# A change to a kernel

A Trainium2 kernel in raw Bass. Each change is traced through the code before it is run; then its result is given, and at the end why.

## The inputs

From the reference program:

~~~python
kernel_name = 'mk_adaln_ffn_d1_seqx_r8_f6dec9'
~~~

The reference program's inputs, by name, type and shape:

~~~text
x: float32 [128, 32, 256]
cond_1024: float32 [128, 128]
L0_cond_W3: float32 [128, 256]
L0_cond_b3: float32 [256]
L0_cond_W2: float32 [256, 256]
L0_cond_b2: float32 [256]
L0_ffn_gate_weight: float32 [64, 256]
L0_ffn_inv_mapping: int32 [8, 8]
L0_ffn_mask_up_W: float32 [8, 256, 8]
L0_ffn_gate_W: float32 [8, 176, 256]
L0_ffn_gate_qa: float32 [8, 8, 8, 256]
L0_ffn_gate_qb: float32 [8, 8, 176, 8]
L0_ffn_gate_scale: float32 [8, 176]
L0_ffn_up_W: float32 [8, 176, 256]
L0_ffn_up_qa: float32 [8, 8, 8, 256]
L0_ffn_up_qb: float32 [8, 8, 176, 8]
L0_ffn_up_scale: float32 [8, 176]
L0_ffn_down_W: float32 [8, 256, 176]
L0_ffn_down_qa: float32 [8, 8, 8, 176]
L0_ffn_down_qb: float32 [8, 8, 256, 8]
L0_ffn_down_scale: float32 [8, 256]
L0_ffn_sh_gate_W: float32 [352, 256]
L0_ffn_sh_up_W: float32 [352, 256]
L0_ffn_sh_down_W: float32 [256, 352]
~~~

## The kernel

This version passes the check below. Parts that the changes do not touch are left out, as marked.

~~~python
from contextlib import ExitStack, nullcontext
import concourse.bass as bass
from concourse import mybir
F32 = mybir.dt.float32
F32R = mybir.dt.float32r
I32 = mybir.dt.int32
ALU = mybir.AluOpType
ACT = mybir.ActivationFunctionType
AX = mybir.AxisListType.X
P = 128
BATCH, SEQ, H, COND = 128, 32, 256, 128
TOKENS = BATCH * SEQ
CH = 512
NCH = TOKENS // CH
CB = CH // SEQ
TT = CH // P
KH = H // P
E, F, K, R, TOPK = 64, 8, 8, 8, 6
KR = K * R
I = 176
TAIL = I - P
CW = KR + TAIL
ISH = 2 * I
SB = [(0, P), (P, P), (2 * P, ISH - 2 * P)]
XA, XGA, XC, XUB, XW = 0, P, 2 * P, 2 * P + CW, 3 * P + CW
QB = KH * XW
QGA, QGC, QUC, QUB = QB, QB + P, QB + P + CW, QB + P + 2 * CW
QW = 2 * P + 2 * CW
DN = QB + QW
SPLIT = DN + 2 * H
PIECES = NCH - 2
PW = -(-SPLIT // (2 * PIECES)) * 2
SPLITW = PW * PIECES
ADR = SPLITW
MU = ADR + 2 * KR
RAWW = MU + KH * P
BW2, BGW, BSG, BSD = 0, KH * H, KH * H + KH * E, KH * H + KH * E + KH * 2 * ISH
BOOT = BSD + 3 * H
CONSTS = P + 3
NEG = -1.0e9
GONE = -3.0e38
ABSENT = 3.0e38
class Unit:
    def __init__(self, e, c, k, p, w):
        self.e, self.c, self.k, self.p, self.w = e, c, k, p, w
        self.now, self.last, self.same = k + 1, k + p, k
def steps(eng):
    def unit(i, t, j=0):
        return Unit(i * 2 + t // NCH, j * 2 + t % NCH, i * NCH + (j + t // 2), t % 2, (t // NCH) % 2)
    yield None, unit(0, 0), unit(0, 1), (0, None), None
    pairs = F // 2
    with eng.Fori(0, pairs) as i:
        for t0 in (0, NCH):
            with eng.Fori(0, (NCH - 2) // 2) as j:
                for t in (t0 + 1, t0 + 2):
                    yield unit(i, t - 1, j), unit(i, t, j), unit(i, t + 1, j), (t, j), i < pairs - 1
            for t in (t0 + NCH - 1, t0 + NCH):
                yield unit(i, t - 1), unit(i, t), unit(i, t + 1), (t, None), i < pairs - 1
def build(nc, xT, condT, W3, vecs, consts, inv, boot, raw_d, scale_d, outT):
    soft_d = nc.dram_tensor("soft_scratch", (NCH * (E + F), CH), F32, kind="Internal").ap()
    packed_d = nc.dram_tensor("packed_scratch", (NCH * 3 * E, CH), F32, kind="Internal").ap()
    with ExitStack() as ctx:
        def sb(name, cols, dt=F32):
            return ctx.enter_context(nc.sbuf_tensor(name, [P, cols], dt))
        def carve(arena, sizes):
            out, at = [], 0
            for n in sizes:
                out.append(arena[:, at:at + n])
                at += n
            assert at <= arena.shape[1], (at, arena.shape)
            return out
        y = sb("y", KH * TOKENS)[:, :].rearrange("p (k t) -> p k t", k=KH)
        hs = sb("h_split", 2 * KH * TOKENS, F32R)[:, :].rearrange("p (s k t) -> p s k t", s=2, k=KH)
# ... lines 74 to 77 left out
        raw = sb("raw", RAWW)
# ... lines 79 to 81 left out
        eye, lomask, rowno = cst[:, 0:P], cst[:, P:P + 1], cst[:, P + 1:P + 3]
        onehot = sb("onehot", 2 * E)
        vec = sb("vectors", 2 * KH)
        b3s, b2s = vec[:, 0:KH], vec[:, KH:2 * KH]
        tail2 = sb("tail_hi_lo", CH, F32R)
        RA = sb("arena_r", 16 * CH + 2 * SPLITW, F32R)
        FA = sb("arena_f", 13 * CH)
        used = 2 * KH * CH + CH + 5 * TT * E + TT * (E + F) + TT * E + 2 * CH + TT * 8 + 2 * TT + 2 * TT * F + KH * CB
        LEFT = 13 * CH - used - CH
        (W2s, GWs, SGs, SDs, xcs, hSs, sfs) = carve(
            RA, [2 * KH * H, KH * 2 * E, 2 * KH * 2 * ISH, 2 * 3 * H, 2 * KH * CH, 3 * 2 * CH, 2 * CH])
        W2s = W2s.rearrange("p (s k m) -> p s k m", s=2, k=KH)
        GWs = GWs.rearrange("p (k m) -> p k m", k=KH)
        SGs = SGs.rearrange("p (s k m) -> p s k m", s=2, k=KH)
        SDs = SDs.rearrange("p (s b m) -> p s b m", s=2, b=3)
        xcs = xcs.rearrange("p (s k t) -> p s k t", s=2, k=KH)
        hSs = hSs.rearrange("p (b s t) -> p b s t", b=3, s=2)
        sfs = sfs.rearrange("p (s t) -> p s t", s=2)
        (xc_, hf_, RLs, lg, ex, rep, wsel, z, st, wTs, sS, mS, top, sm, rs, gm, gs, vs, _, sTs) = carve(
            FA, [KH * CH, KH * CH, CH, TT * E, TT * E, TT * E, TT * E, TT * E, TT * (E + F), TT * E, CH, CH,
                 TT * 8, TT, TT, TT * F, TT * F, KH * CB, LEFT, CH])
        xc = xc_.rearrange("p (k t) -> p k t", k=KH)
        hf = hf_.rearrange("p (k t) -> p k t", k=KH)
        lg, ex, rep, wsel, z, st, top = (v.rearrange("p (j e) -> p j e", j=TT)
                                         for v in (lg, ex, rep, wsel, z, st, top))
        W3s, cTs, invs = xc_[:, 0:H], xc_[:, H:H + BATCH], z[:, 0, :].bitcast(I32)
        invf, invn = ex[:, 0, :], ex[:, 1, :]
        SDraw = hf_[:, 0:3 * H]
        r2 = carve(RA, [CH] * 16 + [2 * SPLITW])
        Vg, Vu, Xg, Xu, Ahi, Alo, Rhi, Rlo = (r2[2 * n:2 * n + 2] for n in range(8))
        Wt = [W_even[:, :].rearrange("p (s m) -> p s m", s=2), r2[16].rearrange("p (s m) -> p s m", s=2)]
        f2 = carve(FA, [CH] * 13)
        wexp, wdn, scl = (f2[2 * n:2 * n + 2] for n in range(3))
        ap, sA, sC, mA, mC, adc, adp = f2[6:13]
        PS = ctx.enter_context(nc.psum_tensor("ps", [P, 8, CH], F32))
        pC, pA, pB, pG, pad, pa = (PS[:, n, :] for n in range(6))
        pY = PS[:, 6:8, :]
        APK = slice(P - 32, P - 32 + 3 * K)
        TAILS = slice(KR, CW)
        def sem(name):
            return ctx.enter_context(nc.semaphore(name))
        def sems(names):
            return [sem(n) for n in names.split()]
        def pairs(names):
            return [[sem(n + "_even"), sem(n + "_odd")] for n in names.split()]
        (consts_in, x_in, boot_in, sd_in, raw_in, soft_out, y_out) = sems(
            "consts_in x_in boot_in sd_in raw_in soft_out y_out")
        (inv_f, inv_n, inv_w, inv_c, onehot_ok, q_mm, q_ok, boot_hi, w2_lo, boot_lo) = sems(
            "inv_f inv_n inv_w inv_c onehot_ok q_mm q_ok boot_hi w2_lo boot_lo")
        (vsum_ok, xsum_ok, xc_ok, xc_hi, xc_lo, h_mm, hf_ok, h_hi, h_lo, rl_mm, rl_cp, tl_mm, lg_ok) = sems(
            "vsum_ok xsum_ok xc_ok xc_hi xc_lo h_mm hf_ok h_hi h_lo rl_mm rl_cp tl_mm lg_ok")
        (top_ok, absent_ok, rep_ok, dl_ok, ex_ok, sm_ok, rs_ok, wsel_ok, wn_ok, wT_mm, wT_cp, fl_mm) = sems(
            "top_ok absent_ok rep_ok dl_ok ex_ok sm_ok rs_ok wsel_ok wn_ok wT_mm wT_cp fl_mm")
        (z_neg, z_all, tot_ok, gm_ok, z_sub, z_exp, gs_ok, gr_ok, soft_ok, sT_mm, sT_cp, s_hi, s_lo) = sems(
            "z_neg z_all tot_ok gm_ok z_sub z_exp gs_ok gr_ok soft_ok sT_mm sT_cp s_hi s_lo")
        (sg_mm, s_sil, s_mul, s_ahi, s_alo, sy_mm, sy_add) = sems("sg_mm s_sil s_mul s_ahi s_alo sy_mm sy_add")
# ... lines 138 to 145 left out
        def f32(v):
            return v.bitcast(F32)
        def when(eng, t, steps_, cond):
            return eng.If(cond) if t in steps_ else nullcontext()
        def real(e):
            if isinstance(e, int):
                return e
            return nc.s_assert_within(e, 0, F - 1, skip_runtime_bounds_check_because="left out in the last pair")
        def chunks(eng, body):
            body(0, True, False)
            with eng.Fori(1, NCH - 1) as c:
                body(c, False, False)
            body(NCH - 1, False, True)
        block = ctx.enter_context(nc.Block())
        @block.sync
        def _(sp):
            sp.dma_start(y[:, :, 0:CH], xT[:, :, 0:CH]).then_inc(x_in, 16)
            sp.dma_start(raw[:, 0:BSD], boot[:, 0:BSD]).then_inc(boot_in, 16)
            sp.dma_start(SDraw, boot[:, BSD:BOOT]).then_inc(sd_in, 16)
            with sp.Fori(1, NCH) as c:
                sp.wait_ge(x_in, c * 16)
                sp.dma_start(y[:, :, bass.ds(c * CH, CH)], xT[:, :, bass.ds(c * CH, CH)]).then_inc(x_in, 16)
            def load_split(e):
                e = real(e)
                sp.dma_start(raw[:, 0:SPLITW], raw_d[bass.ds(e * P, P), 0:SPLITW]).then_inc(raw_in, 16)
                row = scale_d[bass.ds(e, 1), :]
                sp.dma_start(scb[:, :], bass.AP(row.tensor, row.offset, [[0, P], [1, QW + H]])).then_inc(raw_in, 16)
            def load_rest(e):
                sp.dma_start(raw[:, ADR:RAWW], raw_d[bass.ds(real(e) * P, P), ADR:RAWW]).then_inc(raw_in, 16)
            sp.wait_ge(boot_hi, 4)
            sp.wait_ge(w2_lo, 1)
            sp.wait_ge(boot_lo, 3)
            load_split(0)
            load_rest(0)
            def store(c):
                sp.wait_ge(sT_cp, c + 1)
                sp.dma_start(soft_d[bass.ds(c * (E + F), E + F), :], sTs[0:E + F, :]).then_inc(soft_out, 16)
                sp.wait_ge(s_hi, c + 1)
                sp.dma_start(packed_d[bass.ds(c * 3 * E, E), :], f32(sfs[0:E, 0, :])).then_inc(soft_out, 16)
                sp.dma_start(packed_d[bass.ds(c * 3 * E + 2 * E, E), :], f32(sfs[0:E, 0, :])).then_inc(soft_out, 16)
                sp.wait_ge(s_lo, c + 1)
                sp.dma_start(packed_d[bass.ds(c * 3 * E + E, E), :], f32(sfs[0:E, 1, :])).then_inc(soft_out, 16)
            def next_split(e):
                sp.wait_ge(piece_hi, e * PIECES)
                sp.wait_ge(piece_lo, e * PIECES)
                sp.wait_ge(g_mm, e)
                load_split(e)
            def next_rest(e):
                sp.wait_ge(adw_hi, e)
                sp.wait_ge(adw_lo, e)
                load_rest(e)
# ... lines 197 to 221 left out
            for prev, cur, nxt, (t, _j), more in steps(sp):
                if prev is None:
                    sp.wait_ge(soft_out, 64 * (NCH - 2))
                    sp.wait_ge(sg_mm, 3 * NCH)
                    sp.wait_ge(wn_ok, NCH)
# ... lines 227 to 230 left out
                    store(NCH - 1)
                    sp.wait_ge(soft_out, 64 * NCH)
                    continue
                with when(sp, t, (15, 16), more):
# ... lines 235 to 241 left out
            with sp.Fori(0, NCH // 2) as c:
                for p in (0, 1):
                    sp.wait_ge(y_add[p], c + ((F - 1) * NCH // 2 + 1))
                    sp.dma_start(outT[:, :, bass.ds((c * 2 + p) * CH, CH)], y[:, :, bass.ds((c * 2 + p) * CH, CH)]
                                 ).then_inc(y_out, 16)
            sp.wait_ge(y_out, 16 * NCH)
        @block.tensor
        def _(pe):
            def product(out, parts, first=True, last=True):
                for n, (lhsT, rhs) in enumerate(parts):
                    mm = pe.matmul(out, lhsT, rhs, start=first and n == 0, stop=last and n == len(parts) - 1)
                return mm
            def three(w_hi, w_lo, v_hi, v_lo):
                return [(w_hi, v_hi), (w_lo, v_hi), (w_hi, v_lo)]
            pe.wait_ge(consts_in, 16 * 5)
            for m in range(KH):
                mm = product(PS[:, 2, m * BATCH:(m + 1) * BATCH], [(W3s[:, m * P:(m + 1) * P], cTs)])
            mm.then_inc(q_mm, 1)
            def h_products(c):
                pe.wait_ge(xc_hi, c + 1)
                pe.wait_ge(xc_lo, c + 1)
                pe.wait_ge(hf_ok, c)
                for m in range(KH):
                    ms = slice(m * P, (m + 1) * P)
                    mm = product(PS[:, m, :], [x for k in range(KH) for x in
                                               three(W2s[:, 0, k, ms], W2s[:, 1, k, ms], xcs[:, 0, k, :], xcs[:, 1, k, :])])
                mm.then_inc(h_mm, 1)
            def h_of(c):
                return [[hs[:, s, k, bass.ds(c * CH, CH)] for k in range(KH)] for s in (0, 1)]
            pe.wait_ge(boot_hi, 1)
            pe.wait_ge(w2_lo, 1)
            pe.wait_ge(onehot_ok, 1)
            h_products(0)
            pe.wait_ge(boot_hi, 4)
            pe.wait_ge(boot_lo, 3)
            def shared_up(c, b):
                at, n = SB[b]
                hh, hl = h_of(c)
                pe.wait_ge(s_mul, c * 3 + b)
                for g in (0, 1):
                    ms = slice(2 * at + g * n, 2 * at + (g + 1) * n)
                    mm = product(PS[0:n, 4 + g, :], [x for k in range(KH) for x in
                                                     three(SGs[:, 0, k, ms], SGs[:, 1, k, ms], hh[k], hl[k])])
                mm.then_inc(sg_mm, 1)
            def shared_down(c, b):
                n = SB[b][1]
                pe.wait_ge(s_ahi, c * 3 + b + 1)
                pe.wait_ge(s_alo, c * 3 + b + 1)
                if b == 0:
                    pe.wait_ge(sy_add, c)
                for m in range(KH):
                    ms = slice(m * P, (m + 1) * P)
                    mm = product(PS[:, 6 + m, :], three(SDs[0:n, 0, b, ms], SDs[0:n, 1, b, ms],
                                                        hSs[0:n, b, 0, :], hSs[0:n, b, 1, :]),
                                 first=b == 0, last=b == 2)
                mm.then_inc(sy_mm, 1)
            def gather(c):
                pe.wait_ge(wT_cp, c + 1)
                for j in range(TT // 2):
                    mm = product(PS[:, 3, (TT // 2 + j) * P:(TT // 2 + j + 1) * P],
                                 [(wTs[:, j * P:(j + 1) * P], onehot[:, :])])
                mm.then_inc(fl_mm, 1)
            def groups_to_rows(c):
                pe.wait_ge(soft_ok, c + 1)
                pe.wait_ge(tot_ok, c + 1)
                for j in range(TT):
                    mm = pe.transpose(PS[0:E + F, 2, j * P:(j + 1) * P], st[:, j, :], eye)
                mm.then_inc(sT_mm, 1)
            def g_products(e, bank):
                pe.wait_ge(raw_in, e * 48 + 48)
                pe.wait_ge(a3_ok, e)
                pe.wait_ge(g3g_ok, e)
                pe.wait_ge(g3u_ok, e)
                product(bank[:, 0:XW], [(raw[:, MU + k * P:MU + (k + 1) * P], raw[:, k * XW:(k + 1) * XW])
                                        for k in range(KH)]).then_inc(g_mm, 1)
# ... lines 317 to 352 left out
            def w(n, s, at, width=P, rows=slice(0, P)):
                return Wt[n.w][rows, s, at:at + width]
            def from_h(n, at, width=P):
                hh, hl = h_of(n.c)
                return [x for k in range(KH) for x in
                        three(w(n, 0, k * XW + at, width), w(n, 1, k * XW + at, width), hh[k], hl[k])]
            def adapters_in(n, fresh):
                if fresh:
                    pe.wait_ge(piece_hi, n.e * PIECES + PIECES)
                    pe.wait_ge(piece_lo, n.e * PIECES + PIECES)
                    pe.wait_ge(a3_ok, n.e + 1)
                pe.wait_ge(ap_ok[1 - n.p], n.last)
                product(pa, from_h(n, XA), last=False)
                pe.wait_ge(pka_in[n.p], n.same * 16 + 16)
                product(pa, [(A3[APK, n.w, :], Xg[n.p][APK, :])], first=False).then_inc(a_mm[n.p], 1)
            def down_adapter(n, fresh):
                if fresh:
                    pe.wait_ge(adw_hi, n.e + 1)
                    pe.wait_ge(adw_lo, n.e + 1)
                pe.wait_ge(hiA[n.p], n.now)
                pe.wait_ge(loA[n.p], n.now)
                pe.wait_ge(thiC[n.p], n.now)
                pe.wait_ge(tloC[n.p], n.now)
                pe.wait_ge(ad_sum[1 - n.p], n.last)
                product(pad, [(ADt[0:CW, n.w, 1, :], tail2[0:CW, :]),
                              (ADt[:, n.w, 0, :], Ahi[n.p]), (ADt[:, n.w, 0, :], Alo[n.p])]).then_inc(ad_mm[n.p], 1)
            def gate_up(n, fresh, between=None):
                packed = slice(0, KR + 3 * K)
                if fresh:
                    pe.wait_ge(g3g_ok, n.e + 1)
                    pe.wait_ge(g3u_ok, n.e + 1)
                pe.wait_ge(mulC[1 - n.p], n.last)
                product(pC[0:CW, :], from_h(n, XC, CW), last=False)
                pe.wait_ge(vg_hi[n.p], n.now)
                pe.wait_ge(vg_lo[n.p], n.now)
                pe.wait_ge(xg_hi[n.p], n.now)
                pe.wait_ge(vu_hi[n.p], n.now)
                pe.wait_ge(vu_lo[n.p], n.now)
                pe.wait_ge(xu_hi[n.p], n.now)
                pe.wait_ge(pk_in[n.p], n.same * 32 + 32)
                up = slice(KR, P)
                product(pC[0:CW, :], [
                    (w(n, 0, QGC, CW), Vg[n.p]), (w(n, 1, QGC, CW, packed), Xg[n.p][packed, :]),
                    (w(n, 0, QUC, CW), Vu[n.p]), (w(n, 1, QUC, CW, up), Xu[n.p][up, :])],
                    first=False).then_inc(gC_mm[n.p], 1)
                if between:
                    between()
                pe.wait_ge(silA[1 - n.p], n.last)
                product(pA, from_h(n, XGA) + [(w(n, 0, QGA), Vg[n.p]), (w(n, 1, QGA, P, packed), Xg[n.p][packed, :])]
                        ).then_inc(gA_mm[n.p], 1)
                pe.wait_ge(mulA[1 - n.p], n.last)
                product(pB, from_h(n, XUB) + [(w(n, 0, QUB), Vu[n.p]), (w(n, 1, QUB), Xu[n.p])]
                        ).then_inc(gB_mm[n.p], 1)
            def down(n):
                pe.wait_ge(hiC[n.p], n.now)
                pe.wait_ge(loC[n.p], n.now)
                pe.wait_ge(ad_hi[n.p], n.now)
                pe.wait_ge(ad_lo[n.p], n.now)
                pe.wait_ge(y_add[1 - n.p], n.last)
                r = slice(0, CW)
                for m in range(KH):
                    dA, dR = DN + m * P, DN + H + m * P
                    mm = product(pY[:, m, :], three(w(n, 0, dA), w(n, 1, dA), Ahi[n.p], Alo[n.p]) +
                                 three(w(n, 0, dR, P, r), w(n, 1, dR, P, r), Rhi[n.p][r, :], Rlo[n.p][r, :]))
                mm.then_inc(y_mm[n.p], 1)
            def last_groups():
                groups_to_rows(NCH - 1)
                pe.wait_ge(sT_cp, NCH)
            for prev, cur, nxt, (t, _j), more in steps(pe):
                if prev is None:
                    pe.wait_ge(s_mul, 3 * NCH)
                    adapters_in(cur, True)
                    gather(NCH - 1)
                    shared_down(NCH - 1, 2)
                    adapters_in(nxt, False)
                    gate_up(cur, True, between=last_groups)
                    pe.wait_ge(z_all, NCH)
                    pe.wait_ge(tot_ok, NCH)
                    g_products(1, pG)
                    continue
                with when(pe, t, (15, 16), more):
                    adapters_in(nxt, t in (7, 15))
                down_adapter(prev, t in (1, 9))
                with when(pe, t, (16,), more):
                    gate_up(cur, t in (8, 16))
                down(prev)
                if t in (8, 16):
                    with pe.If(more):
                        g_products(cur.e + 1, pG)
        @block.scalar
        def _(act):
            def copy(out, in_):
                return act.activation(out, in_, ACT.Copy)
            act.dma_start(W3s, W3).then_inc(consts_in, 16)
            act.dma_start(cTs, condT).then_inc(consts_in, 16)
            act.dma_start(vec[:, :], vecs).then_inc(consts_in, 16)
            act.dma_start(cst[:, :], consts).then_inc(consts_in, 16)
            act.dma_start(invs, bass.AP(inv.tensor, 0, [[0, P], [1, E]])).then_inc(consts_in, 16)
            act.wait_ge(boot_in, 16)
            copy(W2s[:, 0].rearrange("p k m -> p (k m)"), raw[:, BW2:BGW]).then_inc(boot_hi, 1)
            copy(GWs[:, :, 0:E], raw[:, BGW:BSG].rearrange("p (k m) -> p k m", k=KH)).then_inc(boot_hi, 1)
            copy(SGs[:, 0].rearrange("p k m -> p (k m)"), raw[:, BSG:BSD]).then_inc(boot_hi, 1)
            def condition_high(c):
                act.wait_ge(xc_ok, c + 1)
                act.wait_ge(h_mm, c)
                copy(xcs[:, 0], xc).then_inc(xc_hi, 1)
            def h_high(c):
                act.wait_ge(h_mm, c + 1)
                act.wait_ge(h_hi, c)
                act.wait_ge(h_lo, c)
                for m in range(KH):
                    last = act.activation(hf[:, m, :], PS[:, m, :], ACT.Relu, bias=b2s[:, m:m + 1])
                last.then_inc(hf_ok, 1)
                act.wait_ge(hf_ok, c + 1)
                copy(hs[:, 0, :, bass.ds(c * CH, CH)], hf).then_inc(h_hi, 1)
            condition_high(0)
            act.wait_ge(sd_in, 16)
            copy(SDs[:, 0].rearrange("p b m -> p (b m)"), SDraw).then_inc(boot_hi, 1)
            act.wait_ge(boot_hi, 4)
            act.wait_ge(boot_lo, 3)
            h_high(0)
            def shared_silu(c, b):
                n = SB[b][1]
                act.wait_ge(sg_mm, c * 3 + b + 1)
                act.wait_ge(s_mul, c * 3 + b)
                act.activation(sS[0:n, :], PS[0:n, 4, :], ACT.Silu).then_inc(s_sil, 1)
            def shared_high(c, b, first):
                n = SB[b][1]
                act.wait_ge(s_mul, c * 3 + b + 1)
                if not first:
                    act.wait_ge(sy_mm, c * 3 + b - 2)
                copy(hSs[0:n, b, 0, :], mS[0:n, :]).then_inc(s_ahi, 1)
            def routed_rows(c):
                act.wait_ge(wT_mm, c + 1)
                act.wait_ge(fl_mm, c)
                copy(wTs, PS[:, 3, 0:TT * E]).then_inc(wT_cp, 1)
            def groups_exp(c):
                act.wait_ge(z_sub, c + 1)
                act.activation(z, z, ACT.Exp).then_inc(z_exp, 1)
            def group_rows(c):
                act.wait_ge(sT_mm, c + 1)
                act.wait_ge(soft_out, c * 64)
                act.wait_ge(s_lo, c)
                copy(sTs[0:E + F, :], PS[0:E + F, 2, :]).then_inc(sT_cp, 1)
            def group_rows_high(c):
                act.wait_ge(sT_cp, c + 1)
                copy(sfs[0:E, 0, :], sTs[0:E, :]).then_inc(s_hi, 1)
            def g_high(e, bank=pG):
                act.wait_ge(g_mm, e + 1)
                act.wait_ge(a3_ok, e)
                act.wait_ge(g3g_ok, e)
                act.wait_ge(g3u_ok, e)
                copy(Gh[:, :], bank[:, 0:XW]).then_inc(g_hi, 1)
            def phase1(c, first, last):
                act.wait_ge(rl_mm, c + 1)
                act.wait_ge(tl_mm, c)
                copy(RLs, PS[:, 2, :]).then_inc(rl_cp, 1)
                if not first:
                    routed_rows(c - 1)
# ... lines 512 to 533 left out
            def adapters_high(n):
                g, u = slice(0, KR), slice(KR, P)
                act.wait_ge(ap_ok[n.p], n.now)
                act.wait_ge(gB_mm[n.p], n.same)
                copy(Vg[n.p][g, :], ap[g, :]).then_inc(vg_hi[n.p], 1)
                copy(Vu[n.p][u, :], ap[u, :]).then_inc(vu_hi[n.p], 1)
            def adapters_high_again(n):
                g, u = slice(0, KR), slice(KR, P)
                copy(Xg[n.p][g, :], ap[g, :]).then_inc(xg_hi[n.p], 1)
                copy(Xu[n.p][u, :], ap[u, :]).then_inc(xu_hi[n.p], 1)
            for prev, cur, nxt, (t, _j), more in steps(act):
# ... lines 545 to 549 left out
                else:
                    act.wait_ge(ad_mm[prev.p], prev.now)
                    act.wait_ge(ad_sum[1 - prev.p], prev.last)
                    copy(adc[0:KR, :], pad[KR:P, :]).then_inc(ad_cp[prev.p], 1)
                with when(act, t, (15, 16), more):
                    adapters_high(nxt)
                if prev is not None:
                    act.wait_ge(adp_ok[prev.p], prev.now)
                    act.wait_ge(y_mm[prev.p], prev.same)
                    copy(Rhi[prev.p][0:KR, :], adp[0:KR, :]).then_inc(ad_hi[prev.p], 1)
                if prev is None:
                    group_rows(NCH - 1)
# ... lines 562 to 569 left out
                with when(act, t, (16,), more):
# ... lines 571 to 574 left out
                    act.wait_ge(y_mm[cur.p], cur.same)
                    copy(Rhi[cur.p][TAILS, :], mC[TAILS, :]).then_inc(hiC[cur.p], 1)
                    act.wait_ge(ad_mm[1 - cur.p], cur.last)
                    copy(tail2[0:TAIL, :], mC[TAILS, :]).then_inc(thiC[cur.p], 1)
                    act.wait_ge(mulA[cur.p], cur.now)
                    copy(Ahi[cur.p], mA).then_inc(hiA[cur.p], 1)
                    act.wait_ge(loC[cur.p], cur.now)
                    copy(tail2[TAILS, :], f32(Rlo[cur.p][TAILS, :])).then_inc(tloC[cur.p], 1)
                if prev is None:
                    g_high(1)
                if t in (8, 16):
                    with act.If(more):
                        g_high(cur.e + 1)
        @block.vector
        def _(dve):
            sub = ALU.subtract
            dve.wait_ge(consts_in, 16 * 5)
            dve.tensor_copy(invf, invs).then_inc(inv_f, 1)
            dve.wait_ge(inv_f, 1)
            dve.tensor_scalar(invn, invf, 0.0, float(E), ALU.is_lt, ALU.mult).then_inc(inv_n, 1)
            dve.wait_ge(inv_n, 1)
            dve.tensor_tensor(invf, invf, invn, ALU.add).then_inc(inv_w, 1)
            dve.wait_ge(inv_w, 1)
            dve.tensor_scalar(invf, invf, 0.0, float(E - 1), ALU.max, ALU.min).then_inc(inv_c, 1)
            dve.wait_ge(inv_c, 1)
            for n in (0, 1):
                last = dve.tensor_scalar(onehot[:, n * E:(n + 1) * E], invf, rowno[:, n:n + 1], None, ALU.is_equal)
            last.then_inc(onehot_ok, 1)
            dve.wait_ge(q_mm, 1)
            for m in range(KH):
                last = dve.tensor_scalar(q[:, m, :], PS[:, 2, m * BATCH:(m + 1) * BATCH], b3s[:, m:m + 1], 0.0,
                                         ALU.add, ALU.max)
            last.then_inc(q_ok, 1)
            def condition(c):
                xs = y[:, :, bass.ds(c * CH, CH)].rearrange("p k (b s) -> p k b s", s=SEQ)
                dve.wait_ge(x_in, c * 16 + 16)
                dve.wait_ge(xsum_ok, c)
                dve.tensor_reduce(vs.rearrange("p (k b) -> p k b", k=KH), xs, AX, ALU.add).then_inc(vsum_ok, 1)
                dve.wait_ge(vsum_ok, c + 1)
                dve.wait_ge(xc_hi, c)
                dve.wait_ge(xc_lo, c)
                for k in range(KH):
                    last = dve.scalar_tensor_tensor(
                        xc[:, k, :].rearrange("p (b s) -> p b s", s=SEQ), xs[:, k], float(SEQ),
                        vs[:, k * CB:(k + 1) * CB].unsqueeze(2).broadcast_to([P, CB, SEQ]), ALU.mult, ALU.add)
                last.then_inc(xsum_ok, 1)
            condition(0)
            dve.wait_ge(boot_hi, 1)
            dve.tensor_tensor(W2s[:, 1].rearrange("p k m -> p (k m)"), raw[:, BW2:BGW],
                              f32(W2s[:, 0].rearrange("p k m -> p (k m)")), sub).then_inc(w2_lo, 1)
            def shared_mul(c, b):
                n = SB[b][1]
                dve.wait_ge(s_sil, c * 3 + b + 1)
                dve.wait_ge(s_ahi, c * 3 + b)
                dve.wait_ge(s_alo, c * 3 + b)
                dve.tensor_tensor(mS[0:n, :], PS[0:n, 5, :], sS[0:n, :], ALU.mult).then_inc(s_mul, 1)
            def by_group(v):
                return v.rearrange("p j (f k) -> p (j f) k", k=K)
            def groups_masked(c):
                flat = PS[:, 3, TT * E:2 * TT * E].rearrange("p (j e) -> p j e", j=TT)
                dve.wait_ge(fl_mm, c + 1)
                dve.wait_ge(soft_ok, c)
                dve.tensor_scalar(z, flat, 0.0, NEG, ALU.is_equal, ALU.mult).then_inc(z_neg, 1)
                dve.wait_ge(sT_mm, c)
                dve.tensor_reduce(st[:, :, E:E + F], flat.rearrange("p j (f k) -> p j f k", k=K), AX, ALU.add
                                  ).then_inc(tot_ok, 1)
                dve.wait_ge(z_neg, c + 1)
                dve.tensor_tensor(z, z, flat, ALU.add).then_inc(z_all, 1)
            def groups_less_max(c):
                dve.wait_ge(z_all, c + 1)
                dve.tensor_reduce(gm, by_group(z), AX, ALU.max).then_inc(gm_ok, 1)
                dve.wait_ge(gm_ok, c + 1)
                dve.tensor_tensor(by_group(z), by_group(z), gm.unsqueeze(2).broadcast_to([P, TT * F, K]), sub
                                  ).then_inc(z_sub, 1)
            def groups_normalised(c):
                dve.wait_ge(z_exp, c + 1)
                dve.tensor_reduce(gs, by_group(z), AX, ALU.add).then_inc(gs_ok, 1)
                dve.wait_ge(gs_ok, c + 1)
                dve.reciprocal(gs, gs).then_inc(gr_ok, 1)
                dve.wait_ge(gr_ok, c + 1)
                dve.tensor_tensor(st[:, :, 0:E].rearrange("p j (f k) -> p j f k", k=K),
                                  z.rearrange("p j (f k) -> p j f k", k=K),
                                  gs.rearrange("p (j f) -> p j f", j=TT).unsqueeze(3).broadcast_to([P, TT, F, K]),
                                  ALU.mult).then_inc(soft_ok, 1)
            def shared_add(c):
                yc = y[:, :, bass.ds(c * CH, CH)]
                dve.wait_ge(sy_mm, c * 3 + 3)
                dve.tensor_tensor(yc, yc, pY, ALU.add).then_inc(sy_add, 1)
            def g_rows(rows, e, out, cols, ok, bank):
                dve.wait_ge(g_hi, e + 1)
                dve.scalar_tensor_tensor(out[rows, :], f32(Gh[rows, cols]), lomask[rows, :], bank[rows, cols],
                                         ALU.mult, ALU.add).then_inc(ok, 1)
            low, high = slice(0, 3 * K), slice(KR, KR + 3 * K)
            def g_adapters(e, wp, bank=pG):
                g_rows(APK, e, A3[:, wp, :], slice(XA, XA + P), a3_ok, bank)
            def g_gate_up(e, wp, bank=pG):
                dve.wait_ge(piece_lo, e * PIECES + PIECES)
                g_rows(high, e, Wt[wp][:, 1, QGA:QGA + P + CW], slice(XGA, XGA + P + CW), g3g_ok, bank)
                g_rows(low, e, Wt[wp][:, 1, QUB:QUB + P], slice(XUB, XUB + P), g3u_ok, bank)
            def phase1(c, first, last):
# ... lines 675 to 710 left out
                dve.wait_ge(rs_ok, c + 1)
                dve.tensor_tensor(wsel, wsel, rs.unsqueeze(2).broadcast_to([P, TT, E]), ALU.mult).then_inc(wn_ok, 1)
                if not first:
                    groups_normalised(c - 1)
# ... lines 715 to 719 left out
            def adapters_weighted(n):
                dve.wait_ge(a_mm[n.p], n.now)
                dve.wait_ge(wexp_in[n.p], n.same * 16 + 16)
                dve.wait_ge(vg_hi[1 - n.p], n.last)
                dve.wait_ge(vu_hi[1 - n.p], n.last)
                dve.wait_ge(xg_hi[1 - n.p], n.last)
                dve.wait_ge(xu_hi[1 - n.p], n.last)
                dve.wait_ge(vg_lo[1 - n.p], n.last)
                dve.wait_ge(vu_lo[1 - n.p], n.last)
                dve.tensor_tensor(ap, pa, wexp[n.p], ALU.mult).then_inc(ap_ok[n.p], 1)
            def adapters_low(n):
                g, u = slice(0, KR), slice(KR, P)
                dve.wait_ge(gB_mm[n.p], n.same)
                dve.wait_ge(vg_hi[n.p], n.now)
                dve.tensor_tensor(Vg[n.p][u, :], ap[g, :], f32(Vg[n.p][g, :]), sub).then_inc(vg_lo[n.p], 1)
                dve.wait_ge(vu_hi[n.p], n.now)
                dve.tensor_tensor(Vu[n.p][g, :], ap[u, :], f32(Vu[n.p][u, :]), sub).then_inc(vu_lo[n.p], 1)
            def add_y(n):
                yc = y[:, :, bass.ds(n.c * CH, CH)]
                dve.wait_ge(y_mm[n.p], n.now)
                dve.wait_ge(y_add[1 - n.p], n.last)
                dve.tensor_tensor(yc, yc, pY, ALU.add).then_inc(y_add[n.p], 1)
            for prev, cur, nxt, (t, _j), more in steps(dve):
                if prev is None:
                    dve.wait_ge(wT_mm, NCH)
                    adapters_weighted(cur)
                    groups_masked(NCH - 1)
                    groups_less_max(NCH - 1)
                    dve.wait_ge(sg_mm, 3 * NCH)
                    adapters_low(cur)
                    shared_add(NCH - 1)
                    groups_normalised(NCH - 1)
                with when(dve, t, (15, 16), more):
                    adapters_weighted(nxt)
                if prev is not None:
                    n = prev
                    dve.wait_ge(ad_cp[n.p], n.now)
                    dve.wait_ge(ad_hi[1 - n.p], n.last)
                    dve.wait_ge(ad_lo[1 - n.p], n.last)
                    dve.tensor_tensor(adp[0:KR, :], pad[0:KR, :], adc[0:KR, :], ALU.add).then_inc(ad_sum[n.p], 1)
                    dve.wait_ge(ad_sum[n.p], n.now)
                    dve.wait_ge(wdn_in[n.p], n.same * 16 + 16)
                    dve.tensor_tensor(adp[0:KR, :], adp[0:KR, :], wdn[n.p][0:KR, :], ALU.mult).then_inc(adp_ok[n.p], 1)
                    dve.wait_ge(ad_hi[n.p], n.now)
                    dve.tensor_tensor(Rlo[n.p][0:KR, :], adp[0:KR, :], f32(Rhi[n.p][0:KR, :]), sub
# ... lines 765 to 774 left out
                with when(dve, t, (16,), more):
# ... lines 776 to 779 left out
                    dve.wait_ge(loC[1 - n.p], n.last)
                    dve.tensor_tensor(mC[TAILS, :], pC[TAILS, :], sC[TAILS, :], ALU.mult).then_inc(mulC[n.p], 1)
                    dve.wait_ge(hiC[n.p], n.now)
                    dve.wait_ge(y_mm[n.p], n.same)
# ... lines 784 to 788 left out
                    dve.wait_ge(loA[1 - n.p], n.last)
                    dve.tensor_tensor(mA, pB, sA, ALU.mult).then_inc(mulA[n.p], 1)
                    dve.wait_ge(hiA[n.p], n.now)
                    dve.tensor_tensor(Alo[n.p], mA, f32(Ahi[n.p]), sub).then_inc(loA[n.p], 1)
                if prev is not None:
                    add_y(prev)
                if prev is None:
                    g_adapters(1, 1)
                    dve.wait_ge(soft_out, 64 * NCH)
                if t in (8, 16):
                    with dve.If(more):
                        g_adapters(cur.e + 1, 1 - cur.w)
        @block.gpsimd
        def _(pool):
            sub = ALU.subtract
            pool.wait_ge(boot_hi, 3)
            pool.tensor_tensor(GWs[:, :, E:2 * E], raw[:, BGW:BSG].rearrange("p (k m) -> p k m", k=KH),
                               f32(GWs[:, :, 0:E]), sub).then_inc(boot_lo, 1)
            def condition(c):
                for k in range(KH):
                    pool.wait_ge(q_ok, 1)
                    pool.wait_ge(xsum_ok, c + 1)
                    v = xc[:, k, :].rearrange("p (b s) -> p b s", s=SEQ)
                    qc = q[:, k, bass.ds(c * CB, CB)].unsqueeze(2).broadcast_to([P, CB, SEQ])
                    last = pool.tensor_tensor(v, v, qc, ALU.mult)
                last.then_inc(xc_ok, 1)
                pool.wait_ge(xc_hi, c + 1)
                pool.tensor_tensor(xcs[:, 1], xc, f32(xcs[:, 0]), sub).then_inc(xc_lo, 1)
            def h_low(c):
                pool.wait_ge(h_hi, c + 1)
                cols = bass.ds(c * CH, CH)
                pool.tensor_tensor(hs[:, 1, :, cols], hf, f32(hs[:, 0, :, cols]), sub).then_inc(h_lo, 1)
            def fold(e):
                pool.wait_ge(raw_in, e * 48 + 48)
                pool.tensor_tensor(raw[:, QB:QB + QW], raw[:, QB:QB + QW], scb[:, 0:QW], ALU.mult).then_inc(foldQ, 1)
                r = raw[0:KR, DN + H:DN + 2 * H]
                pool.tensor_tensor(r, r, scb[0:KR, QW:QW + H], ALU.mult).then_inc(foldR, 1)
            def piece(e, wp, z, before):
                cols = bass.ds(z * PW, PW)
                pool.wait_ge(foldQ, e + 1)
                pool.wait_ge(foldR, e + 1)
                if before is not None:
                    pool.wait_ge(y_mm[1], before)
                pool.tensor_copy(Wt[wp][:, 0, cols], raw[:, cols]).then_inc(piece_hi, 1)
                pool.wait_ge(piece_hi, e * PIECES + z + 1)
                pool.tensor_tensor(Wt[wp][:, 1, cols], raw[:, cols], f32(Wt[wp][:, 0, cols]), sub).then_inc(piece_lo, 1)
            def adapter_weights(e, wp):
                src = raw[:, ADR:MU].rearrange("p (k m) -> p k m", k=2)
                pool.tensor_copy(ADt[:, wp, :, 0:KR], src).then_inc(adw_hi, 1)
                pool.wait_ge(adw_hi, e + 1)
                pool.tensor_tensor(ADt[:, wp, :, KR:P], src, f32(ADt[:, wp, :, 0:KR]), sub).then_inc(adw_lo, 1)
            condition(0)
            pool.tensor_tensor(SGs[:, 1].rearrange("p k m -> p (k m)"), raw[:, BSG:BSD],
                               f32(SGs[:, 0].rearrange("p k m -> p (k m)")), sub).then_inc(boot_lo, 1)
            pool.wait_ge(boot_hi, 4)
            pool.tensor_tensor(SDs[:, 1].rearrange("p b m -> p (b m)"), SDraw,
                               f32(SDs[:, 0].rearrange("p b m -> p (b m)")), sub).then_inc(boot_lo, 1)
            h_low(0)
            def shared_low(c, b):
                n = SB[b][1]
                pool.wait_ge(s_ahi, c * 3 + b + 1)
                pool.tensor_tensor(hSs[0:n, b, 1, :], mS[0:n, :], f32(hSs[0:n, b, 0, :]), sub).then_inc(s_alo, 1)
            def group_rows_low(c):
                pool.wait_ge(s_hi, c + 1)
                pool.wait_ge(soft_out, c * 64)
                pool.tensor_tensor(sfs[0:E, 1, :], sTs[0:E, :], f32(sfs[0:E, 0, :]), sub).then_inc(s_lo, 1)
            def phase1(c, first, last):
                if last:
# ... lines 857 to 881 left out
            for prev, cur, nxt, (t, j), more in steps(pool):
                with when(pool, t, (16,), more):
                    pool.wait_ge(scl_in[cur.p], cur.same * 16 + 16)
                    pool.wait_ge(silC[cur.p], cur.now)
                    pool.tensor_tensor(sC, sC, scl[cur.p], ALU.mult).then_inc(scC[cur.p], 1)
                    pool.wait_ge(silA[cur.p], cur.now)
                    pool.tensor_tensor(sA, sA, scl[cur.p], ALU.mult).then_inc(scA[cur.p], 1)
# ... lines 889 to 902 left out
def kernel(x, cond_1024, L0_cond_W3, L0_cond_b3, L0_cond_W2, L0_cond_b2, L0_ffn_gate_weight, L0_ffn_inv_mapping,
# ... lines 904 to 910 left out
    def tiles(a):
        return a.reshape(-1, P, a.shape[-1]).transpose(1, 0, 2)
    def T(a):
        return np.swapaxes(np.asarray(a), -1, -2)
    def rk(a):
        return np.asarray(a).transpose(0, 3, 1, 2).reshape(F, KR, a.shape[2])
    x = np.asarray(x)
    xT = tiles(T(x.reshape(TOKENS, H)))
    boot = np.zeros((P, BOOT), f)
# ... lines 920 to 925 left out
    raw = np.zeros((F, P, RAWW), f)
# ... lines 927 to 970 left out
    vecs = np.concatenate([np.asarray(v).reshape(KH, P).T for v in (L0_cond_b3, L0_cond_b2)], axis=1)
# ... lines 972 to 977 left out
    args = [nc.dram_tensor(n, a.shape, mybir.dt.from_np(a.dtype), kind="ExternalInput").ap() for n, a in arrays.items()]
    out = nc.dram_tensor("out_T", (P, KH, TOKENS), F32, kind="ExternalOutput").ap()
# ... lines 980 to 983 left out
~~~

## The check

Each version is built for the chip and then run in the instruction-level simulator with its race detector on. The run must end, and the outputs must be finite and agree with the reference within bounds. A version can fail by a data race, a semaphore race, a deadlock, NaN or inf, wrong values, a read of memory that it has not written, or a refusal by the build. The simulator fills memory that was never written with NaN and refuses most reads of bytes that still belong to an earlier tile.

## Change 1, to the kernel above

~~~diff
--- before.py
+++ after.py
@@ -104,7 +104,7 @@
         hf = hf_.rearrange("p (k t) -> p k t", k=KH)
         lg, ex, rep, wsel, z, st, top = (v.rearrange("p (j e) -> p j e", j=TT)
                                          for v in (lg, ex, rep, wsel, z, st, top))
-        W3s, cTs, invs = xc_[:, 0:H], xc_[:, H:H + BATCH], z[:, 0, :].bitcast(I32)
+        W3s, cTs, invs = sS[:, 0:H], sS[:, H:H + BATCH], z[:, 0, :].bitcast(I32)
         invf, invn = ex[:, 0, :], ex[:, 1, :]
         SDraw = hf_[:, 0:3 * H]
         r2 = carve(RA, [CH] * 16 + [2 * SPLITW])
@@ -124,8 +124,8 @@
             return [sem(n) for n in names.split()]
         def pairs(names):
             return [[sem(n + "_even"), sem(n + "_odd")] for n in names.split()]
-        (consts_in, x_in, boot_in, sd_in, raw_in, soft_out, y_out) = sems(
-            "consts_in x_in boot_in sd_in raw_in soft_out y_out")
+        (q_in, consts_in, x_in, w2_in, gw_in, sg_in, sd_in, raw_in, soft_out, y_out) = sems(
+            "q_in consts_in x_in w2_in gw_in sg_in sd_in raw_in soft_out y_out")
         (inv_f, inv_n, inv_w, inv_c, onehot_ok, q_mm, q_ok, boot_hi, w2_lo, boot_lo) = sems(
             "inv_f inv_n inv_w inv_c onehot_ok q_mm q_ok boot_hi w2_lo boot_lo")
         (vsum_ok, xsum_ok, xc_ok, xc_hi, xc_lo, h_mm, hf_ok, h_hi, h_lo, rl_mm, rl_cp, tl_mm, lg_ok) = sems(
@@ -160,7 +160,10 @@
         @block.sync
         def _(sp):
             sp.dma_start(y[:, :, 0:CH], xT[:, :, 0:CH]).then_inc(x_in, 16)
-            sp.dma_start(raw[:, 0:BSD], boot[:, 0:BSD]).then_inc(boot_in, 16)
+            sp.dma_start(W3s, W3).then_inc(q_in, 16)
+            sp.dma_start(raw[:, BW2:BGW], boot[:, BW2:BGW]).then_inc(w2_in, 16)
+            sp.dma_start(raw[:, BGW:BSG], boot[:, BGW:BSG]).then_inc(gw_in, 16)
+            sp.dma_start(raw[:, BSG:BSD], boot[:, BSG:BSD]).then_inc(sg_in, 16)
             sp.dma_start(SDraw, boot[:, BSD:BOOT]).then_inc(sd_in, 16)
             with sp.Fori(1, NCH) as c:
                 sp.wait_ge(x_in, c * 16)
@@ -253,7 +256,7 @@
                 return mm
             def three(w_hi, w_lo, v_hi, v_lo):
                 return [(w_hi, v_hi), (w_lo, v_hi), (w_hi, v_lo)]
-            pe.wait_ge(consts_in, 16 * 5)
+            pe.wait_ge(q_in, 16 * 3)
             for m in range(KH):
                 mm = product(PS[:, 2, m * BATCH:(m + 1) * BATCH], [(W3s[:, m * P:(m + 1) * P], cTs)])
             mm.then_inc(q_mm, 1)
@@ -270,8 +273,9 @@
                 return [[hs[:, s, k, bass.ds(c * CH, CH)] for k in range(KH)] for s in (0, 1)]
             pe.wait_ge(boot_hi, 1)
             pe.wait_ge(w2_lo, 1)
+            h_products(0)
+            pe.wait_ge(consts_in, 16 * 2)
             pe.wait_ge(onehot_ok, 1)
-            h_products(0)
             pe.wait_ge(boot_hi, 4)
             pe.wait_ge(boot_lo, 3)
             def shared_up(c, b):
@@ -376,7 +380,7 @@
                 pe.wait_ge(ad_sum[1 - n.p], n.last)
                 product(pad, [(ADt[0:CW, n.w, 1, :], tail2[0:CW, :]),
                               (ADt[:, n.w, 0, :], Ahi[n.p]), (ADt[:, n.w, 0, :], Alo[n.p])]).then_inc(ad_mm[n.p], 1)
-            def gate_up(n, fresh, between=None):
+            def gate_up(n, fresh, starting=False):
                 packed = slice(0, KR + 3 * K)
                 if fresh:
                     pe.wait_ge(g3g_ok, n.e + 1)
@@ -395,11 +399,13 @@
                     (w(n, 0, QGC, CW), Vg[n.p]), (w(n, 1, QGC, CW, packed), Xg[n.p][packed, :]),
                     (w(n, 0, QUC, CW), Vu[n.p]), (w(n, 1, QUC, CW, up), Xu[n.p][up, :])],
                     first=False).then_inc(gC_mm[n.p], 1)
-                if between:
-                    between()
+                if starting:
+                    groups_to_rows(NCH - 1)
                 pe.wait_ge(silA[1 - n.p], n.last)
                 product(pA, from_h(n, XGA) + [(w(n, 0, QGA), Vg[n.p]), (w(n, 1, QGA, P, packed), Xg[n.p][packed, :])]
                         ).then_inc(gA_mm[n.p], 1)
+                if starting:
+                    pe.wait_ge(sT_cp, NCH)
                 pe.wait_ge(mulA[1 - n.p], n.last)
                 product(pB, from_h(n, XUB) + [(w(n, 0, QUB), Vu[n.p]), (w(n, 1, QUB), Xu[n.p])]
                         ).then_inc(gB_mm[n.p], 1)
@@ -415,9 +421,6 @@
                     mm = product(pY[:, m, :], three(w(n, 0, dA), w(n, 1, dA), Ahi[n.p], Alo[n.p]) +
                                  three(w(n, 0, dR, P, r), w(n, 1, dR, P, r), Rhi[n.p][r, :], Rlo[n.p][r, :]))
                 mm.then_inc(y_mm[n.p], 1)
-            def last_groups():
-                groups_to_rows(NCH - 1)
-                pe.wait_ge(sT_cp, NCH)
             for prev, cur, nxt, (t, _j), more in steps(pe):
                 if prev is None:
                     pe.wait_ge(s_mul, 3 * NCH)
@@ -425,7 +428,7 @@
                     gather(NCH - 1)
                     shared_down(NCH - 1, 2)
                     adapters_in(nxt, False)
-                    gate_up(cur, True, between=last_groups)
+                    gate_up(cur, True, starting=True)
                     pe.wait_ge(z_all, NCH)
                     pe.wait_ge(tot_ok, NCH)
                     g_products(1, pG)
@@ -443,15 +446,14 @@
         def _(act):
             def copy(out, in_):
                 return act.activation(out, in_, ACT.Copy)
-            act.dma_start(W3s, W3).then_inc(consts_in, 16)
-            act.dma_start(cTs, condT).then_inc(consts_in, 16)
-            act.dma_start(vec[:, :], vecs).then_inc(consts_in, 16)
+            act.dma_start(cTs, condT).then_inc(q_in, 16)
+            act.dma_start(vec[:, :], vecs).then_inc(q_in, 16)
             act.dma_start(cst[:, :], consts).then_inc(consts_in, 16)
             act.dma_start(invs, bass.AP(inv.tensor, 0, [[0, P], [1, E]])).then_inc(consts_in, 16)
-            act.wait_ge(boot_in, 16)
+            act.wait_ge(w2_in, 16)
             copy(W2s[:, 0].rearrange("p k m -> p (k m)"), raw[:, BW2:BGW]).then_inc(boot_hi, 1)
+            act.wait_ge(gw_in, 16)
             copy(GWs[:, :, 0:E], raw[:, BGW:BSG].rearrange("p (k m) -> p k m", k=KH)).then_inc(boot_hi, 1)
-            copy(SGs[:, 0].rearrange("p k m -> p (k m)"), raw[:, BSG:BSD]).then_inc(boot_hi, 1)
             def condition_high(c):
                 act.wait_ge(xc_ok, c + 1)
                 act.wait_ge(h_mm, c)
@@ -466,6 +468,8 @@
                 act.wait_ge(hf_ok, c + 1)
                 copy(hs[:, 0, :, bass.ds(c * CH, CH)], hf).then_inc(h_hi, 1)
             condition_high(0)
+            act.wait_ge(sg_in, 16)
+            copy(SGs[:, 0].rearrange("p k m -> p (k m)"), raw[:, BSG:BSD]).then_inc(boot_hi, 1)
             act.wait_ge(sd_in, 16)
             copy(SDs[:, 0].rearrange("p b m -> p (b m)"), SDraw).then_inc(boot_hi, 1)
             act.wait_ge(boot_hi, 4)
@@ -588,23 +592,6 @@
         @block.vector
         def _(dve):
             sub = ALU.subtract
-            dve.wait_ge(consts_in, 16 * 5)
-            dve.tensor_copy(invf, invs).then_inc(inv_f, 1)
-            dve.wait_ge(inv_f, 1)
-            dve.tensor_scalar(invn, invf, 0.0, float(E), ALU.is_lt, ALU.mult).then_inc(inv_n, 1)
-            dve.wait_ge(inv_n, 1)
-            dve.tensor_tensor(invf, invf, invn, ALU.add).then_inc(inv_w, 1)
-            dve.wait_ge(inv_w, 1)
-            dve.tensor_scalar(invf, invf, 0.0, float(E - 1), ALU.max, ALU.min).then_inc(inv_c, 1)
-            dve.wait_ge(inv_c, 1)
-            for n in (0, 1):
-                last = dve.tensor_scalar(onehot[:, n * E:(n + 1) * E], invf, rowno[:, n:n + 1], None, ALU.is_equal)
-            last.then_inc(onehot_ok, 1)
-            dve.wait_ge(q_mm, 1)
-            for m in range(KH):
-                last = dve.tensor_scalar(q[:, m, :], PS[:, 2, m * BATCH:(m + 1) * BATCH], b3s[:, m:m + 1], 0.0,
-                                         ALU.add, ALU.max)
-            last.then_inc(q_ok, 1)
             def condition(c):
                 xs = y[:, :, bass.ds(c * CH, CH)].rearrange("p k (b s) -> p k b s", s=SEQ)
                 dve.wait_ge(x_in, c * 16 + 16)
@@ -619,9 +606,37 @@
                         vs[:, k * CB:(k + 1) * CB].unsqueeze(2).broadcast_to([P, CB, SEQ]), ALU.mult, ALU.add)
                 last.then_inc(xsum_ok, 1)
             condition(0)
+            dve.wait_ge(q_in, 16 * 3)
+            dve.wait_ge(q_mm, 1)
+            for m in range(KH):
+                last = dve.tensor_scalar(q[:, m, :], PS[:, 2, m * BATCH:(m + 1) * BATCH], b3s[:, m:m + 1], 0.0,
+                                         ALU.add, ALU.max)
+            last.then_inc(q_ok, 1)
+            dve.wait_ge(q_ok, 1)
+            dve.wait_ge(xsum_ok, 1)
+            for k in range(KH):
+                v = xc[:, k, :].rearrange("p (b s) -> p b s", s=SEQ)
+                last = dve.tensor_tensor(v, v, q[:, k, 0:CB].unsqueeze(2).broadcast_to([P, CB, SEQ]), ALU.mult)
+            last.then_inc(xc_ok, 1)
             dve.wait_ge(boot_hi, 1)
             dve.tensor_tensor(W2s[:, 1].rearrange("p k m -> p (k m)"), raw[:, BW2:BGW],
                               f32(W2s[:, 0].rearrange("p k m -> p (k m)")), sub).then_inc(w2_lo, 1)
+            dve.wait_ge(xc_hi, 1)
+            dve.tensor_tensor(xcs[:, 1], xc, f32(xcs[:, 0]), sub).then_inc(xc_lo, 1)
+            dve.wait_ge(consts_in, 16 * 2)
+            dve.tensor_copy(invf, invs).then_inc(inv_f, 1)
+            dve.wait_ge(inv_f, 1)
+            dve.tensor_scalar(invn, invf, 0.0, float(E), ALU.is_lt, ALU.mult).then_inc(inv_n, 1)
+            dve.wait_ge(inv_n, 1)
+            dve.tensor_tensor(invf, invf, invn, ALU.add).then_inc(inv_w, 1)
+            dve.wait_ge(inv_w, 1)
+            dve.tensor_scalar(invf, invf, 0.0, float(E - 1), ALU.max, ALU.min).then_inc(inv_c, 1)
+            dve.wait_ge(inv_c, 1)
+            for n in (0, 1):
+                last = dve.tensor_scalar(onehot[:, n * E:(n + 1) * E], invf, rowno[:, n:n + 1], None, ALU.is_equal)
+            last.then_inc(onehot_ok, 1)
+            dve.wait_ge(h_hi, 1)
+            dve.tensor_tensor(hs[:, 1, :, 0:CH], hf, f32(hs[:, 0, :, 0:CH]), sub).then_inc(h_lo, 1)
             def shared_mul(c, b):
                 n = SB[b][1]
                 dve.wait_ge(s_sil, c * 3 + b + 1)
@@ -747,8 +762,8 @@
                     groups_less_max(NCH - 1)
                     dve.wait_ge(sg_mm, 3 * NCH)
                     adapters_low(cur)
+                    groups_normalised(NCH - 1)
                     shared_add(NCH - 1)
-                    groups_normalised(NCH - 1)
                 with when(dve, t, (15, 16), more):
                     adapters_weighted(nxt)
                 if prev is not None:
@@ -801,7 +816,7 @@
         @block.gpsimd
         def _(pool):
             sub = ALU.subtract
-            pool.wait_ge(boot_hi, 3)
+            pool.wait_ge(boot_hi, 2)
             pool.tensor_tensor(GWs[:, :, E:2 * E], raw[:, BGW:BSG].rearrange("p (k m) -> p k m", k=KH),
                                f32(GWs[:, :, 0:E]), sub).then_inc(boot_lo, 1)
             def condition(c):
@@ -837,13 +852,12 @@
                 pool.tensor_copy(ADt[:, wp, :, 0:KR], src).then_inc(adw_hi, 1)
                 pool.wait_ge(adw_hi, e + 1)
                 pool.tensor_tensor(ADt[:, wp, :, KR:P], src, f32(ADt[:, wp, :, 0:KR]), sub).then_inc(adw_lo, 1)
-            condition(0)
+            pool.wait_ge(boot_hi, 3)
             pool.tensor_tensor(SGs[:, 1].rearrange("p k m -> p (k m)"), raw[:, BSG:BSD],
                                f32(SGs[:, 0].rearrange("p k m -> p (k m)")), sub).then_inc(boot_lo, 1)
             pool.wait_ge(boot_hi, 4)
             pool.tensor_tensor(SDs[:, 1].rearrange("p b m -> p (b m)"), SDraw,
                                f32(SDs[:, 0].rearrange("p b m -> p (b m)")), sub).then_inc(boot_lo, 1)
-            h_low(0)
             def shared_low(c, b):
                 n = SB[b][1]
                 pool.wait_ge(s_ahi, c * 3 + b + 1)
~~~

### Trace

1. Hunks in order.
- `W3s`, `cTs` move from `xc_` to `sS`.
- Semaphores: `boot_in` is replaced; `q_in`, `w2_in`, `gw_in`, `sg_in` appear.
- SP loads `W3s`, and `raw[:, 0:BSD]` in three slices.
- PE: the first wait becomes `q_in` 48, and `h_products(0)` precedes the waits on `consts_in` 32 and `onehot_ok`.
- `gate_up`: the `sT_cp` wait moves from before the `pA` product to before `pB`.
- ACT: DMAs are divided over `q_in` and `consts_in`; the `SGs` copy follows `condition_high(0)`.
- DVE: `condition(0)` comes first, then q, the multiply of `xc`, `w2_lo`, `xc_lo`, the onehot chain and `h_lo`.
- DVE start of phase two: `groups_normalised` comes before `shared_add`.
- Pool: `condition(0)` and `h_low(0)` go; the boot waits become 2, 3, 4.

2. Does `sS` hold both operands, and who else uses its bytes? It has CH = 512 columns and the operands take 256 + 128 = 384. In FA it begins at 1024+1024+512+5*256+288+256 = 4384 and ends at 4896. `SDraw` is in `hf_` (1024..1792), `invs` in `z` (3584..3648), `invf`/`invn` in `ex` (2816..2944). None overlap. The first ordinary writer is `shared_silu(0,0)` after `sg_mm` 1, which PE raises behind its q matmuls. PE matmuls complete in program order, so the read is finished. The move also frees `condition(0)` to write `xc` early.

3. Are counts complete? `q_in` gets 16 each from `W3s` on SP and `cTs`, `vec` on ACT: 48, and both waits ask for 48. `consts_in` gets `cst` and `invs`: 32, and both printed waits ask for 32. Only full totals are awaited, so engine increments arriving partly from several DMAs cannot satisfy a wait early; this is the danger the Trainium skill's DMA page describes for shared semaphores. `w2_in`, `gw_in`, `sg_in` each carry one DMA and are awaited at 16.

4. ACT reads `b2s` in `h_high(0)` with no DMA wait of its own. It waits `h_mm` 1, raised by PE after `q_in` 48, which includes `vec`. DVE reads `b3s` after its own `q_in` 48. DVE reads `rowno` after `consts_in` 32, and PE reaches later uses of `eye` after the same count. Covered.

5. DVE head, chunk 0. `condition(0)` waits `x_in` 16, reduces into `vs`, waits `vsum_ok` 1, writes `xc`, and raises `xsum_ok` to 1. The q operation waits `q_mm` 1, reads bank 2 and raises `q_ok`. The multiply then waits `q_ok` 1 and `xsum_ok` 1, so neither same-engine read-after-write rests on issue order alone. Its q slice `q[:, k, 0:CB]` equals the Pool slice at c = 0. Operands are SBUF, all from partition 0, legal for VectorE.

6. Is bank 2 free for the later router product? PE passes `xc_hi` 1 in `h_products(0)`; that follows `xc_ok` 1, which follows `q_ok`. So the q read of bank 2 precedes any later PE write. `h_products` itself uses banks 0 and 1.

7. Two engines now raise `xc_ok`. Could Pool's increment satisfy `condition_high(0)`? Pool's body for c = 1 waits `xsum_ok` 2, and DVE produces that only after its `xc_ok` increment. The order is fixed. For `xc_lo`, DVE's `condition(1)` waits `xc_lo` 1 before raising `xsum_ok` to 2; Pool's second increment is later. For `h_lo`, `h_high(1)` waits `h_lo` 1 before raising `h_hi` to 2, and Pool's `h_low(1)` waits for that 2. No wait can be met by a substitute increment.

8. Is there a boot cycle? ACT: `w2_in`, `boot_hi` 1; `gw_in`, 2; `xc_ok` 1, `xc_hi`; `sg_in`, 3; `sd_in`, 4; `boot_lo` 3; then `h_high(0)` waits `h_mm` 1. Pool needs only `boot_hi` 2, 3, 4 and yields `boot_lo` 3. DVE needs `q_mm`, `boot_hi` 1, `xc_hi` 1, the constants, then `h_hi` 1. PE yields `q_mm` from DMAs alone, then needs `w2_lo`, `xc_hi`, `xc_lo`, all raised by DVE or ACT before either needs `h_mm`. Every wait is met.

9. Buffers across the boot: `hf` is first written by `h_high(0)` after `boot_lo` 3, so Pool's read of `SDraw` is complete. SP reloads `raw` after `boot_hi` 4, `w2_lo` 1, `boot_lo` 3, covering all readers. `W2s[:, 0]` is read by DVE after `boot_hi` 1; `GWs` by Pool after 2; `SGs` by Pool after 3. `xc` is rewritten at c = 1 only after `xc_hi` 1 and `xc_lo` 1. `hf` is rewritten after `h_hi` 1 and `h_lo` 1.

10. Removing Pool's `condition(0)` also removes its early `q_ok` wait. The helper retains `q_ok` 1 and `xsum_ok` c + 1 for later chunks. Pool's phase1 is partly left out, so its first other instruction is not judged.

11. Phase-two start: `groups_to_rows(7)` writes bank 2; ACT copies it and raises `sT_cp` to 8. `pA` is bank 1, `pB` bank 2. The wait before `pB` therefore still protects the copied bank. But `sA` (3584..4096) covers `z` and most of `st`: can an early `gA_mm` let SiLU overwrite them? PE waits `soft_ok` 8 before the transposes, which ends DVE's use of `z`; the transposes of `st` precede `pA` on PE, so `gA_mm` implies their completion. For `sC` (4096..4608), which touches the last 32 columns of `st`, `group_rows` is printed before ACT's `with when(act, t, (16,), more)` block and waits `sT_mm` 8. That block is partly left out, but `group_rows` leads it.

12. DVE swap: does normalising before `shared_add` create a cycle or race? It waits `z_exp` 8, which needs `z_sub` 8, raised earlier on DVE; the ACT lines around the exp are left out. `shared_add` only waits `sy_mm` 24, raised by PE's `shared_down(7,2)`, which needs no result of normalisation or addition. The former writes `gs`/`st`, the latter `y` from banks 6 and 7: disjoint. PE's first `down` reuses `pY` only after `ad_hi`, which follows `adp_ok`, raised by DVE after `shared_add` in its FIFO. That orders the bank reuse even though `soft_ok` no longer follows the addition.

13. Resources: a net three semaphores are added and no SBUF. The full pair list is left out, so the semaphore total cannot be formed; growth is small.

14. Weighing: the new semaphore sharing, boot reorder and DVE swap all close. The riskiest new access is the earlier `pA` product and the SiLU write to `sA` over `st`, closed by `groups_to_rows(NCH - 1)` preceding `pA` on PE and its `pe.wait_ge(soft_ok, c + 1)`. The forecast is a pass, with remaining doubt in the unprinted lines.

Verdict before the run: it passes the check (chance of passing: 88 in 100).

### Result

The version passed the check.

## Why change 1 passed

A near version failed with a data race:

~~~text
RaceCondition: Single-core race (core 0)
WRITE(arena_f) without proper synchronization with prior op READ(arena_f) which is PE instruction #2, but this WRITE is only synchronized with PE instructions through #0.
Prior Instruction I-621 :  PE Matmult out=[dt.float32@ps_set+1152:[[4096, 128], [1, 128]]] in=[dt.float32@arena_f_set+256:[[6656, 128], [1, 128]], dt.float32@arena_f_set+128:[[6656, 128], [1, 128]]] start_tensor_calc=True stop_tensor_calc=True tile_size=(128, 128) tile_position=(0, 0)  update:S[q_mm]++1
[cut]
~~~

From that version to this one:

~~~diff
--- before.py
+++ after.py
@@ -105,5 +105,5 @@
         lg, ex, rep, wsel, z, st, top = (v.rearrange("p (j e) -> p j e", j=TT)
                                          for v in (lg, ex, rep, wsel, z, st, top))
-        W3s, cTs, invs = xc_[:, 0:H], xc_[:, H:H + BATCH], z[:, 0, :].bitcast(I32)
+        W3s, cTs, invs = sS[:, 0:H], sS[:, H:H + BATCH], z[:, 0, :].bitcast(I32)
         invf, invn = ex[:, 0, :], ex[:, 1, :]
         SDraw = hf_[:, 0:3 * H]
~~~

The easiest place to break is the start of the vector queue. `condition(0)` now runs before any `q_in` or `q_mm` wait, and its `scalar_tensor_tensor` writes `xc`. The PE products for q read `W3s` and `cTs` and only then raise `q_mm`. The alias `W3s, cTs, invs = sS[:, 0:H], sS[:, H:H + BATCH], z[:, 0, :].bitcast(I32)` keeps the two apart: `xc` spans columns 0 to 1024 of `arena_f`, while the operands span 4384 to 4768.

In the near version both lie in `xc_`. Its message names a PE matmul reading `arena_f_set+256` and `+128`, with output at `ps_set+1152`. These are `cTs`, the second half of `W3s`, and bank 2 plus 128, so m = 1. The write into `arena_f` is not named; it is likely that of `condition(0)`. In the old kernel `dve.wait_ge(q_mm, 1)` stood before `condition(0)` and protected the same alias.

In `sS` the next printed writer is `shared_silu(0, 0)`, held by `sg_mm` 1, which PE raises after the q products. The rule, that a write over bytes another engine reads needs a wait on that read's completion, comes from the message and from the Trainium skill's overview of independent engines.

The trace in hindsight. Step 2 decided it: it placed `sS` at 4384 to 4896, found `sg_mm` ahead of the next writer, and saw that the move "frees `condition(0)` to write `xc` early". The near version's race is exactly what it avoids. The counts hold: `q_in` 48, `consts_in` 32, `sA` 3584 to 4096, `sC` over the last 32 columns of `st`, and a net three semaphores. Steps 10, 11, 12 and 13 leaned on left-out lines (Pool's phase1, ACT's start of phase two, the pair list). The pass settles those doubts for the build and the simulator only; the chip was not run.

To carry over. When a vector operation is moved ahead of a wait on a matmul, list the buffers that matmul still reads under other names in the same arena, and check that the moved write does not cover them. For the operands' new home, find the next writer and the wait that holds it.
